# A change to a kernel

A Trainium2 kernel in raw Bass. Each change is traced through the code before it is run; then its result is given, and at the end why.

## The inputs

From the reference program:

~~~python
kernel_name = 'mk_flamingo_gated_d2_seqx_r4_6a84ba'
~~~

The reference program's inputs, by name, type and shape:

~~~text
x: float32 [16, 128, 256]
ctx_1024: float32 [16, 128, 256]
mask_BxSxS2_ff1: float32 [16, 128, 128]
g_xattn: float32 [2]
g_ffn: float32 [2]
L0_xattn_igate_w: float32 [8, 768]
L0_xattn_igate_b: float32 [8]
L0_xattn_fgate_w: float32 [8, 768]
L0_xattn_fgate_b: float32 [8]
L0_xattn_ln_scale: float32 [256]
L0_ffn_router_w: float32 [8, 256]
L0_ffn_expert_bias: float32 [8]
L0_ffn_w1: float32 [8, 512, 256]
L0_ffn_w3: float32 [8, 512, 256]
L0_ffn_w2: float32 [8, 256, 512]
L0_ffn_sw1: float32 [2, 512, 256]
L0_ffn_sw3: float32 [2, 512, 256]
L0_ffn_sw2: float32 [2, 256, 512]
L1_xattn_Wq: float32 [256, 256]
L1_xattn_bq: float32 [256]
L1_xattn_Wk: float32 [256, 256]
L1_xattn_bk: float32 [256]
L1_xattn_Wv: float32 [256, 256]
L1_xattn_bv: float32 [256]
L1_ffn_router_w: float32 [16, 256]
L1_ffn_correction_bias: float32 [16]
L1_ffn_gate_w: float32 [16, 256, 64]
L1_ffn_up_w: float32 [16, 256, 64]
L1_ffn_down_w: float32 [16, 64, 256]
L1_ffn_shared_gate_w: float32 [512, 256]
L1_ffn_shared_up_w: float32 [512, 256]
L1_ffn_shared_down_w: float32 [256, 512]
~~~

## The kernel

This version passes the check below. Parts that the changes do not touch are left out, as marked.

~~~python
from contextlib import ExitStack
import math
import numpy as np
import concourse.bass as bass
from concourse import mybir
F32 = mybir.dt.float32
F32R = mybir.dt.float32r
U32 = mybir.dt.uint32
I32 = mybir.dt.int32
ALU = mybir.AluOpType
ACT = mybir.ActivationFunctionType
AX = mybir.AxisListType
ds = bass.ds
B, S, D = 16, 128, 256
KT = D // 128
T = B * S
CH = 4
NCH = B // CH
NH0, DH0 = 8, 32
NH1, DH1 = 16, 16
HID = 512
HT = HID // 128
E0, NSH0 = 8, 2
# ... lines 24 to 30 left out
CELL_EPS = 1e-6
ROOT0 = math.sqrt(DH0)
BIG = 1e30
# ... lines 34 to 40 stand in the diff
for _name, _n in (("ID", 128), ("PEN", 128), ("BD0", 4), ("PAR", 2), ("REV", 16), ("EPS", 1), ("LNR", 1), ("ONE", 1),
                  ("TRI", 128), ("ONES", 128), ("KEEP", 128), ("STEP", B), ("TILE", NT)):
    C[_name] = _cols
    _cols += _n
C_ID, C_PEN, C_BD0, C_PAR, C_REV, C_EPS, C_LNR, C_ONE, C_TRI, C_ONES, C_KEEP, C_STEP, C_TILE = C.values()
C_END = _cols
def front(nc, X, XNT, ctxT_all, val, cst, small, loads, wg, bg, xn, AT, ET, m_dram, v_loaded, expo0, mrow1, m_first):
    half = CH // 2
    with ExitStack() as ctx:
        sb = lambda n, s, d=F32: ctx.enter_context(nc.sbuf_tensor("g_" + n, s, d))
        numbers = []
        def sem(n):
            handle = ctx.enter_context(nc.semaphore("g_" + n))
            numbers.append(handle.num)
            return handle
        pb = lambda n: ctx.enter_context(nc.psum_tensor("g_" + n, [128, 512], F32))
# ... lines 57 to 64 left out
        turned = [[pb(f"tp{p}{k}") for k in range(KT)] for p in range(2)]
        gate_ps, tok_ps, row_ps, back_ps = pb("gate_ps"), pb("tok_ps"), pb("row_ps"), pb("back_ps")
        x_loaded, ctx_loaded = [sem(f"x_loaded{c}") for c in range(NCH)], sem("ctx_loaded")
        cst_loaded, w_loaded, small_loaded = sem("cst_loaded"), sem("w_loaded"), sem("small_loaded")
# ... lines 69 to 77 left out
        block = ctx.enter_context(nc.Block())
        @block.sync
        def _(sp):
            x, ctxT, ctx_dram, consts = loads
            part = lambda c: slice(c * CH, (c + 1) * CH)
            tokens = lambda c: slice(c * 512, (c + 1) * 512)
# ... lines 84 to 87 left out
            sp.dma_start(wg_sb[:], wg).then_inc(w_loaded, 16)
            sp.dma_start(bg_sb[:], bg).then_inc(w_loaded, 16)
            for c in range(NCH):
                sp.dma_start(ctxT_all[:, :, tokens(c)], ctxT[:, :, tokens(c)]).then_inc(ctx_loaded, 16)
            for dst, src in small:
                sp.dma_start(dst, src).then_inc(small_loaded, 16)
# ... lines 94 to 103 left out
        def _(pool):
            pool.wait_ge(w_loaded, 32)
# ... lines 106 to 248 left out
def cell(nc, X, XNT, ctxT_all, val, v_loaded, m_dram, cst, AT, ET, g_in, g_tanh, lns, ln_tanh, tiles, h, hmv, hstd,
# ... lines 250 to 252 left out
    PIECES = 8
    EARLY = 5
    with ExitStack() as ctx:
        sb = lambda n, s, d=F32: ctx.enter_context(nc.sbuf_tensor("c_" + n, s, d))
        sem = lambda n: ctx.enter_context(nc.semaphore("c_" + n))
        two = lambda f, n, *a: [f(f"{n}{p}", *a) for p in range(2)]
        one_col = sb("one_col", [128, KT, DH0])
        oT = two(sb, "oT", [128, KT + 1, 128])
# ... lines 261 to 263 left out
        score = ctx.enter_context(nc.psum_tensor("c_score", [128, 4 * 512], F32))
# ... lines 265 to 271 left out
        block = ctx.enter_context(nc.Block())
        def wait(eng, counter, value):
            if value > 0:
                eng.wait_ge(counter, value)
# ... lines 276 to 329 left out
        def _(pe):
# ... lines 331 to 341 left out
            def values(i):
                pe.wait_ge(cmat_ready, i + 1)
                for q in range(2):
                    s = 2 * i + q
                    if i == 0:
                        pe.wait_ge(v_loaded, 16)
                        pe.wait_ge(ones_ready, 1)
                    wait(pe, oT_ready, s - 1)
                    for k in range(KT):
                        for r in range(4):
                            n = 4 * k + r
                            pe.matmul(pvT[q][32 * r:32 * r + 32, k * 128:(k + 1) * 128], val[:, s, n * DH0:(n + 1) * DH0],
                                      cmat[i % 2][:, q, k, r], start=True, stop=True, skip_group_check=True)
                    for x in range(2):
                        for r in range(4):
                            n = 2 * r + x
                            last = pe.matmul(pvT[q][32 * r:32 * r + 32, KT * 128:(KT + 1) * 128], one_col[:, x],
                                             cmat[i % 2][:, q, n // 4, n % 4], start=(x == 0), stop=(x == 1),
                                             skip_group_check=True)
                    last.then_inc(pv_ready, 1)
            def turn_back(i):
                wait(pe, h_ready, i)
                for q in range(2):
                    pe.wait_ge(oT_ready, 2 * i + q + 1)
                    for k in range(KT + 1):
                        at = q * D + k * 128 if k < KT else 512 + q * 128
# ... lines 368 to 377 left out
        def _(act):
            act.activation(g_tanh[:], g_in[:], ACT.Tanh).then_inc(tanh_ready, 1)
            def keep_out(i):
                for q in range(2):
                    act.wait_ge(pv_ready, 2 * i + q + 1)
                    wait(act, back_ready, i)
                    act.copy(oT[q][:].rearrange("p k t -> p (k t)"), pvT[q][:, 0:(KT + 1) * 128]).then_inc(oT_ready, 1)
            for i in range(PAIRS):
                wait_expo(act, i)
                wait(act, cmat_ready, i - 1)
                for q in range(2):
                    for k in range(KT):
                        for r in range(4):
                            at = (2 * i + q) * NH0 + 4 * k + r
# ... lines 392 to 455 left out
def attention_tiles(nc):
    t = {}
    with ExitStack() as ctx:
        def sb(n, s, d=F32, on=ctx):
            t[n] = on.enter_context(nc.sbuf_tensor("a_" + n, s, d))
# ... lines 461 to 465 left out
        for n, shape in (("bq4", [128, KT]), ("bkm", [128, 2, KT]), ("bvt", [128, D]), ("nmx0", [128, 4, 4]), ("nmx1", [128, 4, 4]),
                         ("rs", [128, NH1]), ("stats2", [128, B, 6]), ("mean_var2", [128, B, 2]), ("std2", [128, B]),
                         ("rstd2", [128, B]), ("shift2", [128, B])):
# ... lines 469 to 478 left out
        sb("rw_raw", [128, KT * E1])
        sb("rw", [128, 2, KT, E1], F32R)
# ... lines 481 to 484 left out
        sb("eb", [128, E1])
# ... lines 486 to 490 left out
            sb(n, [128, CH, G1])
        sb("largest", [128, CH, 8])
# ... lines 493 to 515 stand in the diff
    U = NB1 * HT
    NU = NCH * U
    PREP0 = B - CH - 1
    with ExitStack() as ctx:
        sem = lambda n: sems.enter_context(nc.semaphore("a_" + n))
        pb = lambda n, k=1: ctx.enter_context(nc.psum_tensor("a_" + n, [128, 512 * k], F32))
        two = lambda f, n, *a: [f(f"{n}{p}", *a) for p in range(2)]
        pair = lambda n: [t[n + "0"], t[n + "1"]]
        XNT, hi, lo, w, bqk, bq4, bkm, bv, bvt, rs, picked = (
            t[n] for n in ("XNT", "hi", "lo", "w", "bqk", "bq4", "bkm", "bv", "bvt", "rs", "picked"))
        stats2, mean_var2, std2, rstd2, shift2 = (t[n] for n in ("stats2", "mean_var2", "std2", "rstd2", "shift2"))
        rw_raw, rw, stats, mean_var, std, rstd, shift, eb = (
# ... lines 528 to 534 left out
        prT, oT, xn = [t[f"prT{g}"] for g in range(4)], t["oT"], t["xn"]
        raw, cb, hhi, hlo = pair("raw"), pair("cb"), pair("hhi"), pair("hlo")
# ... lines 537 to 543 left out
        turned = two(pb, "turned")
# ... lines 545 to 552 left out
        gate = [score[:, 1024 * q:1024 * q + 512] for q in range(2)]
        up = [score[:, 1024 * q + 512:1024 * q + 1024] for q in range(2)]
        y_bank = [turned[0], turned[1], out_ps]
        raw_loaded, rw_loaded, split_done = two(sem, "raw_loaded"), sem("rw_loaded"), sem("split_done")
# ... lines 557 to 559 left out
        xn_turned, hi_ready, lo_ready = sem("xn_turned"), sem("hi_ready"), sem("lo_ready")
        logits_ready, sum_ready, sig_ready = sem("logits_ready"), sem("sum_ready"), sem("sig_ready")
        comb_ready, comb_turned, comb_kept, comb_stored = (sem("comb_ready"), sem("comb_turned"), sem("comb_kept"),
                                                           sem("comb_stored"))
        cb_loaded, cb_used = two(sem, "cb_loaded"), two(sem, "cb_used")
        gu_ready, gu_free, silu_ready = sem("gu_ready"), sem("gu_free"), sem("silu_ready")
        hid_ready, hhi_ready, hlo_ready = sem("hid_ready"), sem("hhi_ready"), sem("hlo_ready")
        h_used, y_free, stored = sem("h_used"), sem("y_free"), sem("stored")
# ... lines 568 to 580 left out
        nth = {part: n + 1 for n, part in enumerate(parts)}
# ... lines 582 to 594 left out
        def wait_bank(eng, part):
            at = lambda part_: bank_nth.get(part_, 7)
# ... lines 597 to 603 left out
        def wait(eng, counter, value):
            if value > 0:
                eng.wait_ge(counter, value)
# ... lines 607 to 615 left out
        def _(sp):
            for p in range(2):
                sp.wait_ge(y_stored[p], 16 * ((NT + 1 - p) // 2))
# ... lines 619 to 623 left out
            sp.dma_start(rw_raw[:], rw_dram.rearrange("p k e -> p (k e)")).then_inc(rw_loaded, 16)
            sp.dma_start(eb[:], eb_dram.rearrange("(o n) -> o n", o=1).broadcast_to([128, E1])).then_inc(rw_loaded, 16)
            sp.dma_start(raw[0][:], w1_dram[0]).then_inc(raw_loaded[0], 16)
            for c in range(2, NCH):
                p = c % 2
                sp.wait_ge(proj_ready, nth[(c - 2, "v", 1)])
# ... lines 630 to 757 left out
            def values(s, g):
                c, j = s // CH, s % CH
                if g == 0:
                    wait_kept(pe, (c, "v", j // 2))
                    wait(pe, o_ready, s)
                wait_prT(pe, s, g)
                for i in range(4):
                    head = 8 * (i // 2) + 2 * g + i % 2
                    last = pe.matmul(out_ps[32 * i:32 * i + 32, g * 128:(g + 1) * 128], v1[c % 2][:, j, head],
                                     prT[g][:, i], start=True, stop=True, skip_group_check=True)
                last.then_inc(pv_ready, 1)
# ... lines 769 to 1051 left out
        def _(dve):
# ... lines 1053 to 1236 left out
            def last_block_lo(third):
                dve.wait_ge(block_hi, 1 if third == 0 else 2)
                cols = slice(third * WN // 3, (third + 1) * WN // 3)
                dve.tensor_tensor(blocks[2][1][:, cols], raw[1][:, cols], blocks[2][0][:, cols].bitcast(F32), ALU.subtract
                                  ).then_inc(block_lo, 1)
            def hidden(u):
                c, n = u // U, u % U
                b, ht, q = n // HT, n % HT, u % 2
                if b == 0:
                    dve.wait_ge(silu_ready, u + 1)
                    dve.tensor_tensor(hid[q], act_g[q], up[q], ALU.mult).then_inc(gu_free, 1)
                else:
# ... lines 1249 to 1255 left out
                    dve.wait_ge(silu_ready, u + 1)
                    dve.tensor_tensor(hid[q], hid[q], act_g[q], ALU.mult).then_inc(gu_free, 1)
                dve.drain().then_inc(hid_ready, 1)
                dve.wait_ge(hhi_ready, u + 1)
                dve.tensor_tensor(hlo[q][:], hid[q], hhi[q][:].bitcast(F32), ALU.subtract).then_inc(hlo_ready, 1)
            def add_chunk(c):
                dve.wait_ge(h_used, (c + 1) * U)
                for j in range(CH):
# ... lines 1264 to 1266 left out
                    if j % 2 == 1:
                        last.then_inc(y_free, 1)
# ... lines 1269 to 1352 left out
def top1(dve, src, oh, mx, rev, shape):
# ... lines 1354 to 1359 left out
    dve.drain()
    dve.tensor_reduce(mx, oh, AX.X, ALU.max)
# ... lines 1362 to 1368 stand in the diff
    HALF = CH // 2
    LATE = (2, 3)
    with ExitStack() as ctx:
        sb = lambda n, s, d=F32: ctx.enter_context(nc.sbuf_tensor("f_" + n, s, d))
# ... lines 1373 to 1386 stand in the diff
        N = B * E0
        lg, oh0, oh1, l2 = (raw1[:, N * n:N * (n + 1)].rearrange("p (s b e) -> p s b e", s=B, b=1) for n in range(4))
        chosen, total, running, pos, over = (raw1[:, N * n:N * (n + 1)].rearrange("p (e s) -> p e s", e=E0) for n in range(4, 9))
        lgT = raw1[0:NCH * E0, WN - 512:WN]
        ended = raw1[0:1, N * 9:N * 9 + NT * E0].rearrange("p (i e) -> p i e", i=NT)
# ... lines 1392 to 1395 left out
        gate, up = two(pb, "gate"), two(pb, "up")
        y_bank = [pb(f"y{n}") for n in range(3)]
        choice = pb("choice")
        turned = [choice, y_bank[2]]
# ... lines 1400 to 1403 left out
        hi_ready, lo_ready = sem("hi_ready"), sem("lo_ready")
        logits_ready, logits_kept, logits_turned, logits_taken = (sem("logits_ready"), sem("logits_kept"), sem("logits_turned"),
# ... lines 1406 to 1408 left out
        choice_done = sem("choice_done")
        slots_ready, weights_ready = sem("slots_ready"), sem("weights_ready")
        scattered, scattered2 = two(sem, "scattered"), two(sem, "scattered2")
# ... lines 1412 to 1418 stand in the diff
        gate_cols = lambda k, ht: slice(k * HID + ht * 128, k * HID + (ht + 1) * 128)
        up_cols = lambda k, ht: slice((KT + k) * HID + ht * 128, (KT + k) * HID + (ht + 1) * 128)
        down_cols = lambda ht: slice(2 * KT * HID + ht * D, 2 * KT * HID + (ht + 1) * D)
# ... lines 1422 to 1441 stand in the diff
                pool.wait_ge(hn_ready, LATE.index(c) + 1)
                for s in range(c * CH, (c + 1) * CH):
                    last = pool.tensor_tensor(X[:, s, :], X[:, s, :], h[:, s, :], ALU.add)
                last.then_inc(added, 1)
            def homes(k, part):
                at = slice(part * B // 2, (part + 1) * B // 2)
                pool.tensor_copy(XN[:, at, D:D + 1].bitcast(I32), home[:, k, at].rearrange("p (s o) -> p s o", o=1))
                pool.tensor_copy(XN[:, at, D + 1:D + 2], slot_weight[:, at, k:k + 1])
            def scatter(k, s, done):
                pool.indirect_dma_start(xg_dram, bass.IndirectOffsetOnAxis(ap=slots[:, k, s:s + 1], axis=0),
                                        XN[:, s, :], None).then_inc(done, 16)
# ... lines 1453 to 1458 left out
            pool.wait_ge(slots_blank, 16)
# ... lines 1460 to 1471 left out
        def _(pe):
            def turn(c, half):
                pe.wait_ge(xn_dve, c + 1)
                pe.wait_ge(xn_act, c + 1)
                wait(pe, lo_ready, 2 * c)
                for k in range(KT):
                    for j in range(HALF):
                        at = k * 256 + j * 128
                        last = pe.transpose(turned[half][:, at:at + 128], XN[:, c * CH + half * HALF + j, k * 128:(k + 1) * 128],
                                            cst[:, C_ID:C_ID + 128])
# ... lines 1482 to 1492 stand in the diff
                pe.wait_ge(logits_kept, 1)
                for j in range(CH):
                    last = pe.transpose(choice[:, j * NCH * E0:(j + 1) * NCH * E0], lgT[:, j * 128:(j + 1) * 128],
                                        cst[0:NCH * E0, C_ID:C_ID + NCH * E0])
# ... lines 1497 to 1504 left out
            def gate_up(u):
                c, n = u // U, u % U
                b, ht, q = n // HT, n % HT, u % 2
                wait(pe, gu_free, u - 1)
                if n == 0:
                    pe.wait_ge(lo_ready, 2 * c + 2)
# ... lines 1511 to 1522 stand in the diff
                b, ht, q = n // HT, n % HT, u % 2
                whi, wlo = shared[b]
                for part, h_, ready in ((0, hhi, hhi_ready), (1, hlo, hlo_ready)):
                    pe.wait_ge(ready, u + 1)
                    for j in range(CH):
                        use = 2 * c + j // 2
                        if n == 0 and part == 0 and j % 2 == 0:
                            if use == 2:
                                pe.wait_ge(lo_ready, 2 * NCH)
                            wait(pe, y_free, use - 2)
# ... lines 1533 to 1537 left out
                last.then_inc(h_used, 1)
# ... lines 1539 to 1555 left out
        def _(act):
# ... lines 1557 to 1565 left out
            def normalise(c):
                act.wait_ge(shift_ready, c + 1)
                for s in range(c * CH + HALF, (c + 1) * CH):
                    last = act.activation(XN[:, s, 0:D], X[:, s, :], ACT.Identity, bias=shift[:, s:s + 1],
                                          scale=rstd[:, s:s + 1])
# ... lines 1571 to 1581 stand in the diff
                act.copy(hhi[u % 2][:], hid_of(u)).then_inc(hhi_ready, 1)
            def block1_hi(half):
# ... lines 1584 to 1589 stand in the diff
            normalise(0)
            keep_hi(0, 0)
            keep_hi(0, 1)
            block1_hi(1)
            deviation(1, 2)
# ... lines 1595 to 1600 stand in the diff
                    deviation(2, 4)
                elif u == 12:
                    act.wait_ge(diff_ready, 1)
# ... lines 1604 to 1611 left out
        def _(dve):
# ... lines 1613 to 1626 left out
            def normalise(c):
# ... lines 1628 to 1633 left out
                for s in range(c * CH, c * CH + HALF):
                    last = dve.scalar_tensor_tensor(XN[:, s, 0:D], X[:, s, :], mean_var[:, s, 0:1],
                                                    rstd[:, s:s + 1].broadcast_to([128, D]), ALU.subtract, ALU.mult)
# ... lines 1637 to 1645 stand in the diff
            flat = lambda a: a[:].rearrange("p s b e -> p (s b e)")
            cols = lambda a: a[:].rearrange("p e s -> p (e s)")
            def block1_lo(third):
                dve.wait_ge(block_hi, 1 if third == 0 else 2)
                cols = slice(third * WN // 3, (third + 1) * WN // 3)
                dve.tensor_tensor(shared[1][1][:, cols], raw1[:, cols], shared[1][0][:, cols].bitcast(F32), ALU.subtract
                                  ).then_inc(block_lo, 1)
            def logits():
                dve.wait_ge(logits_ready, 1)
                dve.tensor_scalar(lgT[:], choice[0:NCH * E0, :], eb[0:NCH * E0], None, ALU.add).then_inc(logits_kept, 1)
# ... lines 1656 to 1714 left out
            def experts_of_tiles():
# ... lines 1716 to 1723 left out
                dve.tensor_copy(tile_expert[:], expert_c[:]).then_inc(choice_done, 1)
# ... lines 1725 to 1731 left out
                dve.drain()
                dve.tensor_tensor(slot_weight[:, :, 1:2], slot_weight[:, :, 0:1], e2[:], ALU.mult).then_inc(weights_ready, 1)
# ... lines 1734 to 1740 stand in the diff
                dve.wait_ge(hhi_ready, u + 1)
                dve.scalar_tensor_tensor(hlo[q][:], hid_of(u), 1.0, hhi[q][:].bitcast(F32), ALU.mult, ALU.subtract).then_inc(hlo_ready, 1)
            def add_half(c, half):
                dve.wait_ge(h_used, (c + 1) * U)
                for j in range(half * HALF, (half + 1) * HALF):
                    last = dve.scalar_tensor_tensor(X[:, c * CH + j, :],
# ... lines 1747 to 1752 stand in the diff
            statistics(0)
            normalise(0)
# ... lines 1755 to 1758 left out
            for u in range(NU):
# ... lines 1760 to 1799 left out
                    positions()
                elif u == 13:
# ... lines 1802 to 1816 stand in the diff
        pb = lambda n: ctx.enter_context(nc.psum_tensor("t_" + n, [128, 512], F32))
# ... lines 1818 to 1833 stand in the diff
            if not isinstance(value, int) or value > 0:
                eng.wait_ge(counter, value)
        def over(eng, body):
            body(0, 0, 1)
            body(1, 1, 2 - 1)
            pairs = (NT - 5) // 2
# ... lines 1840 to 1844 left out
        inside = lambda i, n: not isinstance(i, int) or i < n
        @block.sync
        def _(sp):
            def load(i, p, nth):
                wait(sp, xt_ready, i - 1)
                wait(sp, dest_ready, i - 1)
                sp.dma_start(x[p][:], xg_dram[ds(i * 128, 128), :]).then_inc(x_loaded[p], 16)
                if isinstance(i, int) and i == NT - 1:
                    for dst, src, loaded in later:
                        sp.dma_start(dst, src).then_inc(loaded, 16)
            sp.wait_ge(h_used, LAST_FIRST_BLOCK)
            over(sp, load)
        @block.gpsimd
        def _(pool):
            def send(i, p, nth):
                pool.wait_ge(y_ready, i + 1)
                pool.sem_inc(sent, 1)
                pool.indirect_dma_start(y_dram, bass.IndirectOffsetOnAxis(ap=dest[p][:, 0:1].bitcast(U32), axis=0), y[p][:],
                                        None).then_inc(y_stored[p], 16)
            over(pool, send)
        @block.tensor
        def _(pe):
            def turn_x(i, p, nth):
                pe.wait_ge(x_loaded[p], nth * 16)
                wait(pe, xT_ready, i)
                for k in range(KT):
# ... lines 1871 to 1885 stand in the diff
                for h in range(HT):
                    last = pe.transpose(h_turned[:, h * 128:(h + 1) * 128], hid[p][:, h * 128:(h + 1) * 128],
                                        cst[:, C_ID:C_ID + 128])
                last.then_inc(ht_ready, 1)
            def down(i, p, e):
                if isinstance(i, int) and i == 0:
                    pe.wait_ge(y_free, 2 * NCH)
                pe.wait_ge(hidT_ready, i + 1)
                wait(pe, y_ready, i - 1)
                for h in range(HT):
                    at = 2 * KT * HID + h * D
                    last = pe.matmul(y_ps[p][:, 0:D], hidT[p][:, h], W[:, ds(e, 1), at:at + D],
                                     start=(h == 0), stop=(h == HT - 1))
                last.then_inc(down_ready, 1)
            expert = lambda i: pe.value_load(tile_expert[0:1, ds(i, 1)], min_val=0, max_val=E0 - 1)
            def body(i, p, nth):
# ... lines 1902 to 1938 stand in the diff
                dve.wait_ge(up_ready, i + 1)
                wait(dve, ht_ready, i - 1)
                dve.tensor_tensor(hid[p][:], act_g[p][:], up[p][:], ALU.mult).then_inc(hid_ready, 1)
                wait(dve, y_stored[p], (nth - 1) * 16)
# ... lines 1943 to 1950 left out
            dve.wait_ge(h_used, NSH0 * HT * NCH)
# ... lines 1952 to 1955 left out
def program(nc, x, ctx_in, ctxT, mask, consts, token_homes, blank_rows, g_xattn, g_ffn, wg, bg, ln_scale, rw0, eb0, w0,
            wqkv, bqk, bv, rw1, eb1, w1, out):
    m_dram = nc.dram_tensor("m_rows", (128, 128), F32, kind="Internal").ap()
    xg_dram = nc.dram_tensor("slot_tokens", (NT * 128, D + 2), F32, kind="Internal").ap()
    y_dram = nc.dram_tensor("outputs", (2 * T + NT * 128, D), F32, kind="Internal").ap()
    comb_dram = nc.dram_tensor("comb_rows", (NCH * E1 * CH, 128), F32, kind="Internal").ap()
    with ExitStack() as ctx:
        sb = lambda n, s, d=F32: ctx.enter_context(nc.sbuf_tensor(n, s, d))
        X = sb("X", [128, B, D])
        cst = sb("cst", [128, C_END])
        g_in = sb("g_in", [128, 4])
        g_tanh = sb("g_tanh", [128, 4])
        slots_blank, v_loaded = ctx.enter_context(nc.semaphore("p_slots_blank")), ctx.enter_context(nc.semaphore("p_v_loaded"))
        t = attention_tiles(nc)
        y_stored, k_loaded, m_loaded = ([ctx.enter_context(nc.semaphore(f"p_{n}{p}")) for p in range(2)]
                                        for n in ("y_stored", "k_loaded", "m_loaded"))
        w_loaded, ones_ready = (ctx.enter_context(nc.semaphore(n)) for n in ("p_w_loaded", "p_ones_ready"))
        later = [(t["w"][:], wqkv.rearrange("w p k n -> p w k n"), w_loaded), (t["bqk"][:], bqk, w_loaded),
# ... lines 1974 to 1977 left out
        with ExitStack() as ctx1:
            sb1 = lambda n, s, d=F32: ctx1.enter_context(nc.sbuf_tensor(n, s, d))
            W = sb1("W", [128, E0, WN])
            slots, slot_weight = sb1("slots", [128, 2, B], U32), sb1("slot_weight", [128, B, 2])
            tile_expert = sb1("tile_expert", [1, NT], I32)
# ... lines 1983 to 1989 stand in the diff
            raw = W[:, E0 - 1, :]
            with ExitStack() as ctx2:
# ... lines 1992 to 2001 stand in the diff
                    XNT, AT, ET = sb0("XNT0", [128, KT, T]), sb0("AT", [128, 128]), sb0("ET", [128, 128])
                    ctxT_all, val = sb0("ctxT_all", [128, KT, T]), sb0("val", [128, B, D])
                    row = lambda a, n: a.rearrange("(o n) -> o n", o=1).broadcast_to([128, n])
                    small = [(g_in[:, 0:2], row(g_xattn, 2)), (g_in[:, 2:4], row(g_ffn, 2)), (lns[:], row(ln_scale, D)),
                             (home[:], token_homes), (eb[:], eb0), (rw_raw[:], rw0.rearrange("p k e -> p (k e)"))]
                    dead = front(nc, X, XNT, ctxT_all, val, cst, small, (x, ctxT, ctx_in, consts), wg, bg, h, AT[:], ET[:],
                                 m_dram, v_loaded, cell_tiles[1][0], cell_tiles[0][1], m_first)
                    cell(nc, X, XNT, ctxT_all, val, v_loaded, m_dram, cst, AT, ET, g_in, g_tanh, lns, ln_tanh, cell_tiles,
# ... lines 2010 to 2028 stand in the diff
    c = np.zeros((128, C_END), np.float32)
    p = np.arange(128)
# ... lines 2031 to 2048 left out
def kernel(**inputs):
# ... lines 2050 to 2062 left out
    w0 = [ffn_block(a["L0_ffn_sw1"][i].T, a["L0_ffn_sw3"][i].T, a["L0_ffn_sw2"][i].T) for i in range(NSH0)]
# ... lines 2064 to 2071 left out
    bqk = _np.stack([a["L1_xattn_" + n].reshape(KT, 128).T for n in ("bq", "bk")], axis=1)
# ... lines 2073 to 2094 left out
~~~

## The check

Each version is built for the chip and then run in the instruction-level simulator with its race detector on. The run must end, and the outputs must be finite and agree with the reference within bounds. A version can fail by a data race, a semaphore race, a deadlock, NaN or inf, wrong values, a read of memory that it has not written, or a refusal by the build. The simulator fills memory that was never written with NaN and refuses most reads of bytes that still belong to an earlier tile.

## Change 1, to the kernel above

~~~diff
--- before.py
+++ after.py
@@ -34,7 +34,8 @@
 WN = 6 * HID
 RW = (2 * NCH - 1) * E0
 DOWN_COLS = 4 * HID
-LATE_COLS = 3 * HID
+LATE_COLS = WN - HID
+BELOW_MIDDLE = 8456
 LAST_FIRST_BLOCK = NSH0 * HT * NCH - HT
 NT = 2 * T // 128 + E0 - 1
 _cols, C = 0, {}
@@ -493,23 +494,27 @@
         sb("one", [128, CH, 1])
         sb("one2", [128, CH, 1])
         with ExitStack() as room:
-            for n, shape in (("kbd1", [128, KT, 2, CH, 128]), ("qT0", [128, KT, CH, 128]), ("qT1", [128, KT, CH, 128]),
-                             ("kbd0", [128, KT, 2, CH, 128]), ("keyT1", [128, KT, CH, 128]), ("keyT0", [128, KT, CH, 128]),
-                             ("v10", [128, CH, NH1, 32]), ("v11", [128, CH, NH1, 32]), ("sc0", [128, 4, 4, 128]),
-                             ("sc1", [128, 4, 4, 128]), ("pen0", [128, CH, 128]), ("pen1", [128, CH, 128]),
-                             ("pr0", [128, 4, 4, 128]), ("pr1", [128, 4, 4, 128]), ("w", [128, 3, KT, D]), ("prT3", [128, 4, 128]),
-                             ("oT", [128, 4, 128]), ("o_sb0", [128, D]), ("o_sb1", [128, D]), ("bv", [128, D]), ("bqk", [128, 2, KT])):
+            for n, shape in (("kbd1", [128, KT, 2, CH, 128]), ("qT1", [128, KT, CH, 128]), ("qT0", [128, KT, CH, 128]),
+                             ("kbd0", [128, KT, 2, CH, 128]), ("sc0", [128, 4, 4, 128]), ("sc1", [128, 4, 4, 128]),
+                             ("pr0", [128, 4, 4, 128]), ("pr1", [128, 4, 4, 128]), ("prT3", [128, 4, 128]),
+                             ("oT", [128, 4, 128]), ("o_sb0", [128, D]), ("o_sb1", [128, D]),
+                             ("keyT1", [128, KT, CH, 128]), ("keyT0", [128, KT, CH, 128]),
+                             ("v10", [128, CH, NH1, 32]), ("v11", [128, CH, NH1, 32]), ("pen0", [128, CH, 128]),
+                             ("pen1", [128, CH, 128]), ("w", [128, 3, KT, D]), ("bv", [128, D]), ("bqk", [128, 2, KT])):
                 sb(n, shape, F32, room)
         for n in ("hhi0", "hhi1", "hlo0", "hlo1"):
             sb(n, [128, 512], F32R)
-        for n in ("act_g0", "act_g1", "hid0", "hid1"):
+        for n in ("act_g0", "act_g1"):
             sb(n, [128, 512])
         sb("raw1", [128, WN])
+        sb("block2hi", [128, WN], F32R)
+        sb("block2lo", [128, WN], F32R)
+        sb("between", [128, 2048 + 4 * 512 + 512])
         sb("xn", [128, CH, D])
         sb("cb0", [128, HT, 512])
         sb("cb1", [128, HT, 512])
-        sb("block2hi", [128, WN], F32R)
-        sb("block2lo", [128, WN], F32R)
+        for n in ("hid0", "hid1"):
+            sb(n, [128, 512])
     return t
 def attention_feed_forward(nc, block, sems, X, t, ctxT_dram, mask_dram, cst, tanh_col, rw_dram, eb_dram, w1_dram, comb_dram, out, tanh1_col,
                            y_dram, y_stored, w_loaded, k_loaded, m_loaded, ones_ready):
@@ -1362,7 +1367,7 @@
     dve.drain()
     dve.tensor_tensor(oh, oh, bc(mx), ALU.is_equal)
     dve.drain()
-def shared_feed_forward(nc, block, sems, X, XN, plain, W, w_dram, under_tokens, raw1, raw1_loaded, shared, rw, eb, h, hstd, cst, home, slots_blank,
+def shared_feed_forward(nc, block, sems, X, XN, plain, W, W_hi, x_halves, w_dram, under_tokens, raw1, raw1_loaded, shared, rw, eb, h, hstd, cst, home, slots_blank,
                         xg_dram, slots, slot_weight, tile_expert, tanh_col):
     U = NSH0 * HT
     NU = NCH * U
@@ -1373,14 +1378,11 @@
         sem = lambda n: sems.enter_context(nc.semaphore("f_" + n))
         pb = lambda n: ctx.enter_context(nc.psum_tensor("f_" + n, [128, 512], F32))
         two = lambda f, n, *a: [f(f"{n}{p}", *a) for p in range(2)]
-        with nc.sbuf_tensor("f_plain2", [128, 3 * 512], F32) as plain2:
-            pass
-        xhi, xlo = sb("xhi", [128, KT, T], F32R), sb("xlo", [128, KT, T], F32R)
         hhi, hlo = two(sb, "hhi", [128, 512], F32R), two(sb, "hlo", [128, 512], F32R)
         hid1 = sb("hid1", [128, 512])[:]
-        plain2 = [plain2[:, 512 * n:512 * (n + 1)] for n in range(3)]
-        act_of = lambda u: (plain2 if u >= NU - U else plain)[u % 2]
-        hid_of = lambda u: hid1 if u % 2 else (plain2 if u >= NU - U else plain)[2]
+        hid_of = lambda u: hid1 if u % 2 else plain[u >= NU - U]
+        SPLIT = {16: 3, 17: 4, 18: 5, 25: 6, 26: 7, 28: 2, 29: 0, 30: 1}
+        nth_split = {e: n + 1 for n, e in enumerate(SPLIT.values())}
         hrstd = sb("hrstd", [128, B])
         stats, mean_var = sb("stats", [128, B, 6]), sb("mean_var", [128, B, 2])
         std, rstd, shift = (sb(n, [128, B]) for n in ("std", "rstd", "shift"))
@@ -1412,7 +1414,8 @@
         gu_ready, gu_free, silu_ready = sem("gu_ready"), sem("gu_free"), sem("silu_ready")
         hid_ready, hhi_ready, hlo_ready = sem("hid_ready"), sem("hhi_ready"), sem("hlo_ready")
         h_used, y_free = sem("h_used"), sem("y_free")
-        w_loaded = sem("w_loaded")
+        w_loaded, late_loaded = [sem(f"w_loaded{e}") for e in range(E0)], sem("late_loaded")
+        whi_ready, wlo_ready = sem("whi_ready"), sem("wlo_ready")
         def wait(eng, counter, value):
             if value > 0:
                 eng.wait_ge(counter, value)
@@ -1422,20 +1425,20 @@
         @block.sync
         def _(sp):
             for e in range(under_tokens, 5):
-                sp.dma_start(W[:, e, :], w_dram[NSH0 + e]).then_inc(w_loaded, 16)
+                sp.dma_start(W[:, e, :], w_dram[NSH0 + e]).then_inc(w_loaded[e], 16)
             sp.wait_ge(added, 2)
             sp.wait_ge(s2_done, 2)
             for e in (5, 6):
-                sp.dma_start(W[:, e, :], w_dram[NSH0 + e]).then_inc(w_loaded, 16)
+                sp.dma_start(W[:, e, :], w_dram[NSH0 + e]).then_inc(w_loaded[e], 16)
             sp.wait_ge(choice_done, 1)
-            sp.dma_start(W[:, 7, :], w_dram[NSH0 + 7]).then_inc(w_loaded, 16)
+            sp.dma_start(W[:, 7, :], w_dram[NSH0 + 7]).then_inc(w_loaded[7], 16)
             for p in range(2):
                 sp.wait_ge(scattered[p], 16 * B // 2)
                 sp.wait_ge(scattered2[p], 16 * B // 2)
-            sp.dma_start(W[:, 0, :], w_dram[NSH0]).then_inc(w_loaded, 16)
-            sp.dma_start(W[:, 1, 0:LATE_COLS], w_dram[NSH0 + 1, :, 0:LATE_COLS]).then_inc(w_loaded, 16)
+            sp.dma_start(W[:, 0, :], w_dram[NSH0]).then_inc(w_loaded[0], 16)
+            sp.dma_start(W[:, 1, 0:LATE_COLS], w_dram[NSH0 + 1, :, 0:LATE_COLS]).then_inc(w_loaded[1], 16)
             sp.wait_ge(hlo_ready, NU - U)
-            sp.dma_start(W[:, 1, LATE_COLS:WN], w_dram[NSH0 + 1, :, LATE_COLS:WN]).then_inc(w_loaded, 16)
+            sp.dma_start(W[:, 1, LATE_COLS:WN], w_dram[NSH0 + 1, :, LATE_COLS:WN]).then_inc(late_loaded, 16)
         @block.gpsimd
         def _(pool):
             def add(c):
@@ -1482,11 +1485,11 @@
                 last.then_inc(xn_turned, 1)
             def router():
                 pe.wait_ge(lo_ready, 2 * NCH)
-                passes = [(w_, x_, k) for k in range(KT) for w_, x_ in ((0, xhi), (0, xlo), (1, xhi))]
+                passes = [(w_, x_, k) for k in range(KT) for w_, x_ in ((0, 0), (0, 1), (1, 0))]
                 for m, (w_, x_, k) in enumerate(passes):
                     for c in range(NCH):
                         last = pe.matmul(choice[0:NCH * E0, :], rw[:, w_, k, (NCH - 1 - c) * E0:(2 * NCH - 1 - c) * E0],
-                                         x_[:, k, c * 512:(c + 1) * 512], start=(m == 0 and c == 0),
+                                         x_halves[:, c, x_, k], start=(m == 0 and c == 0),
                                          stop=(m == len(passes) - 1 and c == NCH - 1))
                 last.then_inc(logits_ready, 1)
             def turn_logits():
@@ -1511,12 +1514,12 @@
                 if u == HT:
                     pe.wait_ge(block_lo, 3)
                 whi, wlo = shared[b]
-                tokens = slice(c * 512, (c + 1) * 512)
+                xhi, xlo = (x_halves[:, c, half] for half in range(2))
                 for dst, cols in ((gate, gate_cols), (up, up_cols)):
                     for k in range(KT):
-                        pe.matmul(dst[q][:], whi[:, cols(k, ht)], xhi[:, k, tokens], start=(k == 0), stop=False)
-                        pe.matmul(dst[q][:], whi[:, cols(k, ht)], xlo[:, k, tokens], start=False, stop=False)
-                        last = pe.matmul(dst[q][:], wlo[:, cols(k, ht)], xhi[:, k, tokens], start=False, stop=(k == KT - 1))
+                        pe.matmul(dst[q][:], whi[:, cols(k, ht)], xhi[:, k], start=(k == 0), stop=False)
+                        pe.matmul(dst[q][:], whi[:, cols(k, ht)], xlo[:, k], start=False, stop=False)
+                        last = pe.matmul(dst[q][:], wlo[:, cols(k, ht)], xhi[:, k], start=False, stop=(k == KT - 1))
                 last.then_inc(gu_ready, 1)
             def down(u):
                 c, n = u // U, u % U
@@ -1571,11 +1574,10 @@
                 last.then_inc(xn_act, 1)
             def keep_hi(c, half):
                 act.wait_ge(xn_turned, 2 * c + half + 1)
-                at = c * 512 + half * 256
-                act.copy(xhi[:, :, at:at + 256], turned[half][:].rearrange("p (k t) -> p k t", k=KT)).then_inc(hi_ready, 1)
+                act.copy(x_halves[:, c, 0, :, half * 256:(half + 1) * 256], turned[half][:].rearrange("p (k t) -> p k t", k=KT)).then_inc(hi_ready, 1)
             def silu(u):
                 act.wait_ge(gu_ready, u + 1)
-                act.activation(act_of(u), gate[u % 2][:], ACT.Silu).then_inc(silu_ready, 1)
+                act.activation(hid_of(u), gate[u % 2][:], ACT.Silu).then_inc(silu_ready, 1)
             def keep_hhi(u):
                 act.wait_ge(hid_ready, u + 1)
                 wait(act, h_used, u - 1)
@@ -1584,6 +1586,14 @@
                 act.wait_ge(raw1_loaded, 16)
                 cols = slice(half * WN // 2, (half + 1) * WN // 2)
                 act.copy(shared[1][0][:, cols], raw1[:, cols]).then_inc(block_hi, 1)
+            def split_hi(u):
+                e = SPLIT[u]
+                act.wait_ge(w_loaded[e], 16)
+                if e < 3:
+                    act.wait_ge(h_used, LAST_FIRST_BLOCK)
+                elif e == 3:
+                    act.wait_ge(logits_ready, 1)
+                act.copy(W_hi[:, e], W[:, e, 0:KT * HID]).then_inc(whi_ready, 1)
             unscale(LATE[0])
             block1_hi(0)
             deviation(0, 1)
@@ -1595,6 +1605,8 @@
             for u in range(NU):
                 silu(u)
                 keep_hhi(u)
+                if u in SPLIT:
+                    split_hi(u)
                 if u == 0:
                     unscale(LATE[1])
                 elif u == 3:
@@ -1637,9 +1649,9 @@
                 last.then_inc(xn_dve, 1)
             def keep_lo(c, half):
                 dve.wait_ge(hi_ready, 2 * c + half + 1)
-                at = c * 512 + half * 256
-                dve.tensor_tensor(xlo[:, :, at:at + 256], turned[half][:].rearrange("p (k t) -> p k t", k=KT),
-                                  xhi[:, :, at:at + 256].bitcast(F32), ALU.subtract).then_inc(lo_ready, 1)
+                at = slice(half * 256, (half + 1) * 256)
+                dve.tensor_tensor(x_halves[:, c, 1, :, at], turned[half][:].rearrange("p (k t) -> p k t", k=KT),
+                                  x_halves[:, c, 0, :, at].bitcast(F32), ALU.subtract).then_inc(lo_ready, 1)
             shape = [128, B, 1, E0]
             rev = cst[:, C_REV:C_REV + E0].rearrange("p (a b e) -> p a b e", a=1, b=1).broadcast_to(shape)
             spread = lambda a: a[:].rearrange("p g (k o) -> p g k o", o=1).broadcast_to(shape)
@@ -1734,7 +1746,7 @@
             def hidden(u):
                 q = u % 2
                 dve.wait_ge(silu_ready, u + 1)
-                dve.tensor_tensor(hid_of(u), act_of(u), up[q][:], ALU.mult).then_inc(gu_free, 1)
+                dve.tensor_tensor(hid_of(u), hid_of(u), up[q][:], ALU.mult).then_inc(gu_free, 1)
                 dve.drain().then_inc(hid_ready, 1)
             def low(u):
                 q = u % 2
@@ -1747,6 +1759,11 @@
                                                     y_bank[(2 * c + half) % 3][:, (j % 2) * D:(j % 2 + 1) * D],
                                                     tanh_col, X[:, c * CH + j, :], ALU.mult, ALU.add)
                 last.then_inc(y_free, 1)
+            def split_lo(u):
+                e = SPLIT[u]
+                dve.wait_ge(whi_ready, nth_split[e])
+                gates = W[:, e, 0:KT * HID]
+                dve.tensor_tensor(gates.bitcast(F32R), gates, W_hi[:, e].bitcast(F32), ALU.subtract).then_inc(wlo_ready, 1)
             dve.reciprocal(hrstd[:], hstd[:])
             dve.drain().then_inc(hrstd_ready, 1)
             add_h(0)
@@ -1802,15 +1819,17 @@
                     slot_weights()
                 elif u == 14:
                     experts_of_tiles()
+                elif u in SPLIT:
+                    split_lo(u)
         def add_last(dve):
             for j in range(CH):
                 last = dve.scalar_tensor_tensor(X[:, (NCH - 1) * CH + j, :],
                                                 y_bank[(2 * NCH - 2 + j // 2) % 3][:, (j % 2) * D:(j % 2 + 1) * D],
                                                 tanh_col, X[:, (NCH - 1) * CH + j, :], ALU.mult, ALU.add)
             last.then_inc(y_free, 2)
-        return add_last, w_loaded, choice_done, h_used, y_free
-def routed_tiles(nc, block, sems, W, xg_dram, y_dram, tile_expert, cst, y_stored, later, before):
-    add_last, w_loaded, choice_done, h_used, y_free = before
+        return add_last, late_loaded, wlo_ready, choice_done, h_used, y_free
+def routed_tiles(nc, block, sems, W, W_hi, xg_dram, y_dram, tile_expert, cst, y_stored, later, before):
+    add_last, late_loaded, wlo_ready, choice_done, h_used, y_free = before
     with ExitStack() as ctx:
         sb = lambda n, s, d=F32: ctx.enter_context(nc.sbuf_tensor("t_" + n, s, d))
         sem = lambda n: sems.enter_context(nc.semaphore("t_" + n))
@@ -1818,16 +1837,19 @@
         two = lambda f, n, *a: [f(f"{n}{p}", *a) for p in range(2)]
         x = two(sb, "x", [128, D + 2])
         next_dest, dest = two(sb, "next_dest", [128, 2], I32), two(sb, "dest", [128, 2], I32)
+        y = two(sb, "y", [128, D])
         xT = two(sb, "xT", [128, KT, 128])
-        y = two(sb, "y", [128, D])
+        xT_hi, xT_lo = two(sb, "xT_hi", [128, KT, 128], F32R), two(sb, "xT_lo", [128, KT, 128], F32R)
+        hidT = two(sb, "hidT", [128, HT, 128])
+        sb("under", [128, BELOW_MIDDLE])
         act_g = two(sb, "act_g", [128, HID])
         hid = two(sb, "hid", [128, HID])
-        hidT = two(sb, "hidT", [128, HT, 128])
         gate, up, y_ps = two(pb, "gate"), two(pb, "up"), two(pb, "y_ps")
         x_turned, h_turned = pb("x_turned"), pb("h_turned")
         x_loaded = two(sem, "x_loaded")
         xt_ready, xT_ready, gate_ready, up_ready = sem("xt_ready"), sem("xT_ready"), sem("gate_ready"), sem("up_ready")
         silu_ready, hid_ready, ht_ready, hidT_ready = sem("silu_ready"), sem("hid_ready"), sem("ht_ready"), sem("hidT_ready")
+        xhi_ready = sem("xhi_ready")
         down_ready, y_ready = sem("down_ready"), sem("y_ready")
         dest_ready, sent = sem("dest_ready"), sem("sent")
         def wait(eng, counter, value):
@@ -1871,15 +1893,21 @@
                     last = pe.transpose(x_turned[:, k * 128:(k + 1) * 128], x[p][:, k * 128:(k + 1) * 128],
                                         cst[:, C_ID:C_ID + 128])
                 last.then_inc(xt_ready, 1)
-            def product(i, p, out, part, ready, e):
-                if part == 0:
-                    pe.wait_ge(xT_ready, i + 1)
+            def gates(i, p, e):
+                pe.wait_ge(xT_ready, i + 1)
                 wait(pe, hid_ready, i - 1)
                 for k in range(KT):
-                    at = (part * KT + k) * HID
-                    last = pe.matmul(out[p][:], xT[p][:, k], W[:, ds(e, 1), at:at + HID],
-                                     start=(k == 0), stop=(k == KT - 1))
-                last.then_inc(ready, 1)
+                    cols = slice(k * HID, (k + 1) * HID)
+                    pe.matmul(gate[p][:], xT_hi[p][:, k], W_hi[:, ds(e, 1), cols], start=(k == 0), stop=False)
+                    pe.matmul(gate[p][:], xT_hi[p][:, k], W[:, ds(e, 1), cols].bitcast(F32R), start=False, stop=False)
+                    last = pe.matmul(gate[p][:], xT_lo[p][:, k], W_hi[:, ds(e, 1), cols], start=False, stop=(k == KT - 1))
+                last.then_inc(gate_ready, 1)
+            def ups(i, p, e):
+                wait(pe, hid_ready, i - 1)
+                for k in range(KT):
+                    at = (KT + k) * HID
+                    last = pe.matmul(up[p][:], xT[p][:, k], W[:, ds(e, 1), at:at + HID], start=(k == 0), stop=(k == KT - 1))
+                last.then_inc(up_ready, 1)
             def turn_hidden(i, p):
                 pe.wait_ge(hid_ready, i + 1)
                 wait(pe, hidT_ready, i)
@@ -1902,37 +1930,48 @@
                 e = expert(i)
                 if inside(i, NT - 1):
                     e_next = expert(i + 1)
-                    product(i + 1, 1 - p, gate, 0, gate_ready, e_next)
+                    gates(i + 1, 1 - p, e_next)
+                if inside(i, NT - 2):
+                    turn_x(i + 2, p, nth + 1)
                 turn_hidden(i, p)
                 if inside(i, NT - 1):
-                    product(i + 1, 1 - p, up, 1, up_ready, e_next)
-                if inside(i, NT - 2):
-                    turn_x(i + 2, p, nth + 1)
+                    ups(i + 1, 1 - p, e_next)
                 down(i, p, e)
             turn_x(0, 0, 1)
             pe.wait_ge(choice_done, 1)
-            pe.wait_ge(w_loaded, 16 * (E0 + 1))
+            pe.wait_ge(late_loaded, 16)
+            pe.wait_ge(wlo_ready, E0)
             e0 = expert(0)
-            product(0, 0, gate, 0, gate_ready, e0)
-            product(0, 0, up, 1, up_ready, e0)
+            gates(0, 0, e0)
             turn_x(1, 1, 1)
+            ups(0, 0, e0)
             over(pe, body)
         @block.scalar
         def _(act):
+            def keep_xhi(i, p):
+                act.wait_ge(xt_ready, i + 1)
+                act.copy(xT_hi[p][:].rearrange("p k t -> p (k t)"), x_turned[:, 0:D]).then_inc(xhi_ready, 1)
             def body(i, p, nth):
                 act.wait_ge(gate_ready, i + 1)
                 wait(act, hid_ready, i - 1)
                 act.activation(act_g[p][:], gate[p][:], ACT.Silu).then_inc(silu_ready, 1)
+                if inside(i, NT - 2):
+                    keep_xhi(i + 2, p)
                 act.wait_ge(ht_ready, i + 1)
                 wait(act, down_ready, i - 1)
                 act.copy(hidT[p][:].rearrange("p h t -> p (h t)"), h_turned[:]).then_inc(hidT_ready, 1)
+            keep_xhi(0, 0)
+            keep_xhi(1, 1)
             over(act, body)
         @block.vector
         def _(dve):
             def keep_x(i, p):
                 dve.wait_ge(xt_ready, i + 1)
                 wait(dve, up_ready, i - 1)
-                dve.tensor_copy(xT[p][:].rearrange("p k t -> p (k t)"), x_turned[:, 0:D]).then_inc(xT_ready, 1)
+                dve.tensor_copy(xT[p][:].rearrange("p k t -> p (k t)"), x_turned[:, 0:D])
+                dve.wait_ge(xhi_ready, i + 1)
+                dve.tensor_tensor(xT_lo[p][:].rearrange("p k t -> p (k t)"), x_turned[:, 0:D],
+                                  xT_hi[p][:].rearrange("p k t -> p (k t)").bitcast(F32), ALU.subtract).then_inc(xT_ready, 1)
                 dve.tensor_copy(next_dest[p][:], x[p][:, D:D + 2].bitcast(I32)).then_inc(dest_ready, 1)
             def body(i, p, nth):
                 dve.wait_ge(silu_ready, i + 1)
@@ -1983,7 +2022,7 @@
             room = W[:].rearrange("p e n -> p (e n)")
             under_tokens = 2
             XN = room[:, 0:B * (D + 2)].rearrange("p (s d) -> p s d", s=B)
-            plain = [W[:, 1, LATE_COLS + 512 * n:LATE_COLS + 512 * (n + 1)] for n in range(3)]
+            plain = W[:, 1, LATE_COLS:WN]
             cell_tiles = [[room[:, 4096 * n + 2048 * p:4096 * n + 2048 * (p + 1)]
                            .rearrange("p (q k r t) -> p q k r t", q=2, k=KT, r=4) for p in range(2)] for n in range(4)]
             h = room[:, 16384:16384 + B * D].rearrange("p (s d) -> p s d", s=B)
@@ -1992,10 +2031,15 @@
                 sb2 = lambda n, s, d=F32: ctx2.enter_context(nc.sbuf_tensor(n, s, d))
                 home, hmv, eb = sb2("home", [128, 2, B], I32), sb2("hmv", [128, B, 2]), sb2("eb0", [128, 1])
                 hstd = sb2("hstd", [128, B])
+                rw = sb2("rw0_halves", [128, 2, KT, RW], F32R)
+                with ExitStack() as place:
+                    place.enter_context(nc.sbuf_tensor("under_whi", [128, WN + HID], F32))
+                    whi = place.enter_context(nc.sbuf_tensor("whi", [128, E0, KT * HID], F32R))
+                    plain2 = place.enter_context(nc.sbuf_tensor("plain2", [128, 512], F32))[:]
                 m_first, raw1_loaded = (ctx2.enter_context(nc.semaphore(n)) for n in ("p_m_first", "p_raw1_loaded"))
                 halves_of = lambda n: [sb2(n + half, [128, WN], F32R) for half in ("hi", "lo")]
                 sw0 = halves_of("sw0")
-                rw_raw, rw = room[:, 20480:20480 + KT * RW], sb2("rw0_halves", [128, 2, KT, RW], F32R)
+                rw_raw = room[:, 20480:20480 + KT * RW]
                 with ExitStack() as ctx0:
                     sb0 = lambda n, s, d=F32: ctx0.enter_context(nc.sbuf_tensor(n, s, d))
                     lns, ln_tanh = sb0("lns", [128, D]), sb0("ln_tanh", [128, D])
@@ -2010,19 +2054,20 @@
                          h, hmv, hstd, raw, w0[0], w0[1], sw0, rw_raw[:], rw, blank_rows, xg_dram, slots_blank, m_first,
                          raw1_loaded, dead)
                 block = ctx.enter_context(nc.Block(no_gpsimd_drain=True))
-                before = shared_feed_forward(nc, block, ctx, X, XN, plain, W, w0, under_tokens, raw, raw1_loaded,
+                x_halves = sb2("x_halves", [128, NCH, 2, KT, 512], F32R)
+                before = shared_feed_forward(nc, block, ctx, X, XN, (plain, plain2), W, whi, x_halves, w0, under_tokens, raw, raw1_loaded,
                                              [sw0, halves_of("sw1")], rw, eb, h, hstd, cst, home, slots_blank, xg_dram, slots,
                                              slot_weight, tile_expert, g_tanh[:, 2:3])
             @block.gpsimd
             def _(pool):
-                pool.wait_ge(before[3], NSH0 * HT * NCH)
+                pool.wait_ge(before[4], NSH0 * HT * NCH)
                 for p in range(2):
                     pool.memset(t[f"v1{p}"][:], 0.0)
                 pool.drain()
                 for p in range(2):
                     pool.memset(t[f"v1{p}"][:, :, :, DH1:DH1 + 1], 1.0)
                 pool.drain().then_inc(ones_ready, 1)
-            routed_tiles(nc, block, ctx, W, xg_dram, y_dram, tile_expert, cst, y_stored, later, before)
+            routed_tiles(nc, block, ctx, W, whi, xg_dram, y_dram, tile_expert, cst, y_stored, later, before)
         attention_feed_forward(nc, block, ctx, X, t, ctxT, mask, cst, g_tanh[:, 1:2], rw1, eb1, w1, comb_dram, out,
                                g_tanh[:, 3:4], y_dram, y_stored, w_loaded, k_loaded, m_loaded, ones_ready)
 def constants():
~~~

### Trace

1. Inventory, in diff order.
- Constants: LATE_COLS becomes 2560; BELOW_MIDDLE = 8456 is new.
- Attention tiles: order changes, `between` is added, and block2hi/lo and hid0/1 move.
- Shared phase: xhi/xlo become `x_halves`; act_of is removed; SPLIT, per-expert w_loaded, late_loaded, whi_ready and wlo_ready are added.
- Shared engines: SP loads get own semaphores; router and gate_up index x_halves; silu writes hid_of; split_hi runs on ACT and split_lo on DVE; the returned tuple has six entries.
- Routed phase: xT_hi, xT_lo and xhi_ready are added; gates use three F32R products, ups stay F32, and turn_x moves earlier.
- Program: rw moves first, `whi` and `plain2` are overlaid, and the pool waits on before[4].

2. Layout above the ctx2 base, in floats. With 32-byte rounding, home 32, hmv 32, eb0 8, hstd 16 and rw 2·2·56 = 224 end at 312. Under_whi is 3072+512 = 3584, so whi is 3896..12088 and plain2 12088..12600. Then sw0hi is 312..3384, sw0lo 3384..6456, x_halves 6456..14648 (2048 per chunk) and sw1 14648..20792.

3. Does W_hi[e] overwrite live data?
- e3 is 6968..7992 in chunk 0, e4 7992..9016 in chunks 0 and 1, and e5 9016..10040 in chunk 1. They are written at u = 16, 17, 18, after `act.wait_ge(gu_ready, u + 1)`, so gate_up 0..15 have finished.
- The router reads every chunk; e3 adds `act.wait_ge(logits_ready, 1)`.
- e6 and e7, 10040..12088, lie in chunks 1 and 2. At u = 25, gu_ready is 26 and chunk 2 (u 16..23) is done.
- e2 is 5944..6968, e0 3896..4920 and e1 4920..5944. They touch sw0lo, last used by down(27). `h_used >= 28` closes that.

4. Can the h_used wait at u=28 deadlock? down(27) needs hlo_ready 28, which DVE gave at u=27, before split_lo(28). The y_free values for down(24) must already have come, because keep_hhi(26) waits for h_used 25. No cycle. e7 needs choice_done (u=14); e0 and e1 need the scatters, which follow the slots. SPLIT values 3,4,5,6,7,2,0,1 match nth_split 1..8. PE waits for wlo_ready 8. The head of the DVE elif chain is left out, so whether an earlier branch takes one of these u is not visible.

5. Are the weights ordered? Each `w_loaded[e]` has one increment of 16 and one waiter. ACT reads W, whi_ready orders DVE, and DVE rewrites the same elements in place. PE follows wlo_ready, so the DMA of the up and down columns is covered through that chain. For expert 1, columns 2560..3071 come under late_loaded. That load waits for hlo_ready 24; `plain` is last used at u=22.

6. silu now writes the buffer that low(u-2) reads. At u=2, does anything order silu(2) after low(0)? ACT ran keep_hhi(1), which waits hid_ready 2. That covers low(0) if DVE issues hidden(0), low(0), hidden(1), since hidden ends in a drain. The loop lines are left out. Nothing printed contradicts this order. At u=24 plain2 lies in chunk 2 of x_halves, free after gu_ready 25.

7. Routed tiles, same rounding: x is 2·264 = 528, the four small tiles 32, y 512, xT 512, xT_hi 512, xT_lo 512 and hidT 1024. The sum is 3632, below 3896. Adding 8456 gives 12088, exactly the end of whi, where act_g begins; hid ends at 14136. The overlap with sw0 is covered by SP's h_used 28 and by PE order; the overlap with plain2 and chunk 3 by gate_ready 1, issued after all shared products.

8. Tile pipeline. The prologue is turn_x(0), gates(0), turn_x(1), ups(0). keep_xhi(0) needs xt_ready 1; keep_x(0) gives xT_ready 1 after xhi_ready 1; keep_xhi(1) needs xt_ready 2. body(0): gates(1) needs xT_ready 2, turn_x(2) also needs 2, and ACT's keep_xhi(2) needs xt_ready 3. load(2) asks only for 1. At i=20, turn_x(22) waits xT_ready 22 and x_loaded, with no wait on hid 20. At i=36, keep_xhi(38) is last; i=37 and 38 skip it as PE does (NT = 39). No cycle.

9. Reuse. keep_xhi(i+2) follows gate_ready i+1, so gates(i) no longer read xT_hi[p]. xT_lo is rewritten after up_ready i+1, later than gates(i). x_turned is rewritten only after xT_ready, behind both readers.

10. Both readers of x_turned wait on xt_ready alone. ACT runs `act.copy(xT_hi[p]..., x_turned[:, 0:D])` and DVE first runs `dve.tensor_copy(xT[p]..., x_turned[:, 0:D])`; only the subtract waits for xhi_ready. So two engines may read one bank × quadrant together. The Trainium skill's PSUM page says a read against a read raises PSUM_COLLISION on silicon. As a data race in a simulator it has no writer and both values are fixed. This stays open: a fault on the chip, uncertain under the stated check.

11. Operands: the F32R matmuls pair F32R with F32R. W_hi is written by an F32R copy, and the W gates and xT_lo by F32R outputs. The gate bank gets start at k=0 and stop on the last of six products. gate and up are separate banks.

12. Attention order. The room sum is unchanged, and the outer set, 23040, stays under it. raw1 (3072..6144) covers qT0 and kbd0; kbd0 was already under it, and the chunk-2 scores read both. xn covers keyT0, cb0/cb1 cover v10/v11, as before. hid0/1 cover the pens. block2lo now covers all of pr0 instead of half; its last reader is s=14, before the expert phase. The tiles ahead of the room are left out, so the gap between hid and keyT1 cannot be summed.

13. before[4] in (add_last, late_loaded, wlo_ready, choice_done, h_used, y_free) is h_used, as needed. Eleven more semaphores are taken; the total is not visible.

14. Weighing: overlays, counts and loop ends close. The riskiest new access is the double read of x_turned. Its values are right, and `dve.wait_ge(xhi_ready, i + 1)` holds back xT_ready and thus the next PE write. It would fail first, as a bank conflict, if reads against reads are counted. The likelier forecast is a pass, with that reservation.

Verdict before the run: it passes the check (chance of passing: 62 in 100).

### Result

The version failed with a data race.

~~~text
PsumBankConflict: PSUM bank conflict (core 0): Activation READ(t_x_turned) and the earlier DVE READ(t_x_turned) both use PSUM bank 6, partitions 0-31, and nothing orders them: the earlier instruction is DVE instruction #362 and engine Activation is only synchronized with DVE instructions through #361.
Prior Instruction I-3979 : DVE TensorCopy wait:S[t_xt_ready]>=1 out=[dt.float32@t_xT0_set:[[256, 128], [1, 256]]] in=[dt.float32@t_x_turned_set:[[512, 128], [1, 256]]] 
Current Instruction I-3904 : ACT TensorCopy wait:S[t_xt_ready]>=1 out=[dt.float32r@t_xT_hi0_set:[[256, 128], [1, 256]]] in=[dt.float32@t_x_turned_set:[[512, 128], [1, 256]]]  update:S[t_xhi_ready]++1
~~~

## Trying a fix

Step 10 found this fault: ACT instruction I-3904 and DVE instruction I-3979 both read `t_x_turned`, PSUM bank 6, behind `t_xt_ready` alone, with DVE #362 unordered. The `xhi_ready` wait must stand before the `tensor_copy`, so that both DVE reads follow the ACT read.

~~~diff
--- before.py
+++ after.py
@@ -1969,6 +1969,6 @@
                 dve.wait_ge(xt_ready, i + 1)
                 wait(dve, up_ready, i - 1)
+                dve.wait_ge(xhi_ready, i + 1)
                 dve.tensor_copy(xT[p][:].rearrange("p k t -> p (k t)"), x_turned[:, 0:D])
-                dve.wait_ge(xhi_ready, i + 1)
                 dve.tensor_tensor(xT_lo[p][:].rearrange("p k t -> p (k t)"), x_turned[:, 0:D],
                                   xT_hi[p][:].rearrange("p k t -> p (k t)").bitcast(F32), ALU.subtract).then_inc(xT_ready, 1)
~~~

Both DVE reads now follow `keep_xhi(i)`, and the next ACT read follows `xt_ready`, which PE raises only after `xT_ready` from the DVE subtract. No count changes, and `keep_xhi(i)` waits for nothing that `keep_x(i)` produces, so no cycle arises. The remaining risk is a fault that the first one hid, most likely in the attention layout, whose leading tiles are left out. A pass is likelier. Chance of passing: 77 in 100.

The patched version passed the check.

The run confirms that, with `dve.wait_ge(xhi_ready, i + 1)` ahead of the `tensor_copy`, no bank conflict or other fault is reported; the patched version was not run on a chip. The patch cures the fault. It gives up only the overlap of the DVE copy into `xT[p]` with the ACT copy into `xT_hi[p]`. The attention layout, named as the likeliest place of a hidden fault, showed none.

## Why change 1 failed

The rule comes from the Trainium skill's PSUM page: two engines that access one PSUM bank × quadrant need an order between them, reads against reads included. Before change 1 the printed lines show DVE as the only reader of `x_turned`, so its order with PE was enough.

On a chip, overlapping reads raise PSUM_COLLISION (status 1004) and mostly return wrong data, by the same page; whether these two overlap there was not run.

The trace in hindsight. Step 10 found the pair and the rule, then set it aside: "As a data race in a simulator it has no writer and both values are fixed." That assumed that the checker needs a writer, while the page cited lists ScalarE-read with VectorE-read as colliding.

Step 14 repeated the error with "Its values are right", which the page contradicts for colliding reads. What it says of `dve.wait_ge(xhi_ready, i + 1)` is true, that it holds back `xT_ready` and the next PE write, but in the failing version that orders only the subtract and what follows it. Step 9's "behind both readers" is true against PE's write, but says nothing of reader against reader.

The recounted sums hold: 3632 and 12088 floats, 23040, 39 tiles, eleven semaphores. Step 12's last reader of `pr0` rests on lines that are not printed. The run of the patched version showed no second fault.

To carry over. When a change lets a second engine access a PSUM bank × quadrant, even only to read it or at other columns, check that a wait or a chain of waits orders the two engines' accesses with each other, not only each with the writer. A wait placed after the first of one engine's reads leaves that read open.
